# A change to a kernel

A Trainium2 kernel in Tile for eight cores. Each change is traced through the code before it is run; then its result is given, and at the end why.

## The inputs

From the reference program:

~~~python
kernel_name = 'mk_adaln_d1_jaxref_r8_c2e7fd'
_drawn_inputs = setup_float32
def setup_float32(seed: int=0):
    np.random.seed(seed)
    _w = jnp.asarray
    def _L0_attn_setup():
        import jax, jax.numpy as jnp
        import numpy as np
        B, L, C = (2, 512, 128)
        H, WIN = (16, 128)
        D = C // H
        key = jax.random.key(0)
        ks = jax.random.split(key, 9)
        s = 0.02
        return {'x': jax.random.normal(ks[0], (B, L, C), jnp.float32), 'wq': jax.random.normal(ks[1], (C, C), jnp.float32) * s, 'bq': jnp.zeros((C,), jnp.float32), 'wk': jax.random.normal(ks[2], (C, C), jnp.float32) * s, 'bk': jnp.zeros((C,), jnp.float32), 'wv': jax.random.normal(ks[3], (C, C), jnp.float32) * s, 'bv': jnp.zeros((C,), jnp.float32), 'wo': jax.random.normal(ks[4], (C, C), jnp.float32) * s, 'bo': jnp.zeros((C,), jnp.float32)}
    _L0_attn_in = _L0_attn_setup()
    def _L0_ffn_setup():
        import jax, jax.numpy as jnp
        import numpy as np
        W_SCALE = 0.02
        TOP_K = 2
        key = jax.random.key(0)
        ks = jax.random.split(key, 5)
        B, S, H, I, E = (2, 128, 128, 512, 8)
        return {'x': jax.random.normal(ks[0], (B, S, H), dtype=jnp.float32), 'gate': jax.random.normal(ks[1], (H, E), dtype=jnp.float32) * W_SCALE, 'experts_w1': jax.random.normal(ks[2], (E, H, I), dtype=jnp.float32) * W_SCALE, 'experts_w2': jax.random.normal(ks[3], (E, I, H), dtype=jnp.float32) * W_SCALE, 'experts_w3': jax.random.normal(ks[4], (E, H, I), dtype=jnp.float32) * W_SCALE}
    _L0_ffn_in = _L0_ffn_setup()
    _L0_c = _w((lambda *s: np.random.randn(*s).astype(np.float32) * 0.05)(8, 128))
    _L0_wmod = _w((lambda *s: np.random.randn(*s).astype(np.float32) * 0.05)(128, 6 * 128) * 128 ** (-0.5))
    _d = {'L0_attn_x': _L0_attn_in['x'], 'L0_attn_wq': _L0_attn_in['wq'], 'L0_attn_bq': _L0_attn_in['bq'], 'L0_attn_wk': _L0_attn_in['wk'], 'L0_attn_bk': _L0_attn_in['bk'], 'L0_attn_wv': _L0_attn_in['wv'], 'L0_attn_bv': _L0_attn_in['bv'], 'L0_attn_wo': _L0_attn_in['wo'], 'L0_attn_bo': _L0_attn_in['bo'], 'L0_ffn_gate': _L0_ffn_in['gate'], 'L0_ffn_experts_w1': _L0_ffn_in['experts_w1'], 'L0_ffn_experts_w2': _L0_ffn_in['experts_w2'], 'L0_ffn_experts_w3': _L0_ffn_in['experts_w3'], 'L0_c': _L0_c, 'L0_wmod': _L0_wmod}
    _x0 = _d['L0_attn_x']
    _d['L0_attn_x'] = jax.random.normal(jax.random.fold_in(jax.random.key(0), 1), (8, 256, 128), dtype=_x0.dtype)
    del _x0
    return _d
def setup_float32(seed=0):
    import zlib
    import numpy as np
    out = dict(_drawn_inputs(seed))
    spreads = {'L0_attn_bq': (0.0, 0.8),
     'L0_attn_bk': (0.0, 0.8),
     'L0_attn_bv': (0.0, 0.8),
     'L0_attn_bo': (0.0, 0.323)}
    factors = {'L0_attn_wq': 8.0,
     'L0_attn_wk': 8.0,
     'L0_attn_wv': 8.0,
     'L0_attn_wo': 8.0,
     'L0_ffn_gate': 8.0,
     'L0_ffn_experts_w1': 8.0,
     'L0_ffn_experts_w2': 8.0,
     'L0_ffn_experts_w3': 8.0}
    for name, (base, spread) in spreads.items():
        noise = np.random.default_rng([zlib.crc32(name.encode()), seed]).standard_normal(out[name].shape)
        drawn = base * np.exp(spread * noise) if base else spread * noise
        out[name] = jnp.asarray(drawn.astype(out[name].dtype))
    for name, factor in factors.items():
        out[name] = (out[name] * factor).astype(out[name].dtype)
    return out
def setup_inputs():
    return {k: jnp.asarray(v).astype(jnp.bfloat16) for k, v in setup_float32(0).items()}
~~~

## The kernel

This version passes the check below.

~~~python
from contextlib import ExitStack
import ml_dtypes
import numpy as np
import concourse.bass as bass
import concourse.tile as tile
from concourse import mybir
dt = mybir.dt
BF, F32 = dt.bfloat16, dt.float32
AF = mybir.ActivationFunctionType
OP = mybir.AluOpType
ALL = ("core_a", "core_b", "hbm")
NEG = -30000.0
def input_shard_spec():
    return {"L0_attn_x": (ALL, None, None), "L0_c": (ALL, None)}
C_ID, C_MJ, C_ON, C_MM, C_MA = 0, 128, 132, 260, 516
C_N = C_MA + 128
def _consts():
    t = np.zeros((128, C_N), np.float32)
    i = np.arange(128)
    t[:, C_ID:C_ID + 128] = np.eye(128)
    for j in range(4):
        t[:, C_ON + 32 * j + 8 * j:C_ON + 32 * j + 8 * j + 8] = 1.0
        t[:, C_MJ + j] = (i % 32) // 8 == j
    t[:, C_MM:C_MM + 128] = i[:, None] <= i[None, :]
    t[:, C_MM + 128:C_MM + 256] = i[:, None] >= i[None, :]
    t[:, C_MA:C_MA + 128] = np.where(i[:, None] >= i[None, :], 0.0, NEG)
    return t.astype(ml_dtypes.bfloat16)
def _counts():
    q = np.arange(256)
    r = np.concatenate([np.zeros(256), np.where(q < 128, 128 - q, q - 127)])
    return r[None].astype(ml_dtypes.bfloat16)
def kernel(tc: tile.TileContext, ins: dict, outs: list) -> None:
    nc = tc.nc
    V, S, G, T = nc.vector, nc.scalar, nc.gpsimd, nc.tensor
    out = outs[0]
    I = {k[3:]: v[:] for k, v in ins.items()}
    cdram = nc.inline_tensor(_consts(), name="ktable")
    ndram = nc.inline_tensor(_counts(), name="kcounts")
    with ExitStack() as st:
        sb = st.enter_context(tc.tile_pool(name="sb", bufs=1))
        pp = st.enter_context(tc.tile_pool(name="pp", bufs=1, space=bass.MemoryType.PSUM))
        def t_(name, shape, d=F32):
            return sb.tile(shape, d, name=name)
        def bank(name, shape):
            return pp.tile(shape, F32, name=name, tag="bank", bufs=7)
        every = [t_("every%d" % t, [128, 8, 128], BF) for t in range(2)]
        cc = st.enter_context(tc.collective(replica_groups=[list(range(8))], shared_outs=[e[:] for e in every], sems=2))
        st.enter_context(tc.manual_schedule())
        col = lambda a: a.rearrange("(k o) -> k o", o=1)
        row = lambda a: a.rearrange("(o k) -> o k", o=1)
        xi = t_("xi", [128, 2, 128], BF)
        nc.sync.dma_start(xi[:], I["attn_x"].rearrange("b (p t) c -> p (b t) c", t=2))
        ccol = t_("ccol", [128, 1], BF)
        nc.sync.dma_start(ccol[:], I["c"].rearrange("o k -> k o"))
        wmod = t_("wmod", [128, 768], BF)
        nc.sync.dma_start(wmod[:], I["wmod"])
        kt = t_("kt", [128, C_N], BF)
        nc.sync.dma_start(kt[:], cdram[:, :])
        wqkv = t_("wqkv", [128, 4, 128], BF)
        for i, n in enumerate(("wk", "wq", "wv")):
            nc.sync.dma_start(wqkv[:, i], I["attn_" + n])
        bcol = t_("bcol", [128, 2], BF)
        for i, n in enumerate(("bk", "bq")):
            nc.sync.dma_start(bcol[:, i:i + 1], col(I["attn_" + n]))
        bvrow = t_("bvrow", [1, 128], BF)
        nc.sync.dma_start(bvrow[:], row(I["attn_bv"]))
        cnt = t_("cnt", [1, 512], BF)
        nc.sync.dma_start(cnt[:], ndram[:, :])
        bocol = t_("bocol", [128, 1], BF)
        nc.sync.dma_start(bocol[:], col(I["attn_bo"]))
        nc.sync.dma_start(wqkv[:, 3], I["attn_wo"])
        xs = t_("xs", [128, 2, 128], BF)
        nc.sync.dma_start(xs[:], I["attn_x"].rearrange("b (t p) c -> p (b t) c", t=2))
        gate = t_("gate", [128, 8], BF)
        nc.sync.dma_start(gate[:], I["ffn_gate"])
        w1 = t_("w1", [128, 8, 512], BF)
        w3 = t_("w3", [128, 8, 512], BF)
        w2 = t_("w2", [128, 8, 4, 128], BF)
        for e in range(0, 8, 4):
            r = slice(e, e + 4)
            nc.sync.dma_start(w2[:, r], I["ffn_experts_w2"][r].rearrange("e (p q) h -> p e q h", q=4))
            nc.sync.dma_start(w1[:, r], I["ffn_experts_w1"][r].rearrange("e h i -> h e i"))
            nc.sync.dma_start(w3[:, r], I["ffn_experts_w3"][r].rearrange("e h i -> h e i"))
        warm = t_("warm", [128, 512], BF)
        V.memset(warm[:], 0.0)
        mhalf = t_("mhalf", [128, 2])
        V.memset(mhalf[:], -0.5)
        onesr = t_("onesr", [1, 256], BF)
        V.memset(onesr[:], 1.0)
        ones32 = t_("ones32", [128, 128])
        G.memset(ones32[:], 1.0)
        vm = t_("vm", [128, 2, 4 * 136], BF)
        G.memset(vm[:], 0.0)
        io = t_("io", [128, 8])
        G.iota(io[:], pattern=[[1, 8]], base=0, channel_multiplier=0, allow_small_or_imprecise_dtypes=True)
        pnd = pp.tile([128, 2, 256], F32, name="pnd", tag="nd", bufs=1)
        def dummy(n, w=256):
            for _ in range(n):
                T.matmul(pnd[:].rearrange("p a q -> p (a q)")[:, 0:w], lhsT=warm[:, 0:128], rhs=warm[:, 0:w], start=True, stop=True)
        dummy(16)
        def stats(srcs, mv):
            s6 = t_("s6", [128, len(srcs), 6])
            for k, src in enumerate(srcs):
                V.bn_stats(s6[:, k], src)
            for k in range(len(srcs)):
                V.bn_aggr(mv[:, k], s6[:, k])
        def rsqrt(mv, n):
            rs = t_("rs", [128, n])
            V.tensor_scalar(out=rs[:], in0=mv[:, 0:n, 1], scalar1=1e-5, scalar2=None, op0=OP.add)
            G.tensor_tensor(out=rs[:], in0=rs[:], in1=mhalf[:, 0:n], op=OP.pow)
            return rs
        def normed(src, mv, k, rs):
            hn = t_("hn", [128, 128])
            V.tensor_scalar(out=hn[:], in0=src, scalar1=mv[:, k, 0:1], scalar2=rs[:, k:k + 1], op0=OP.subtract, op1=OP.mult)
            return hn
        sb_tile = sb.tile
        uid = [0]
        def t_(name, shape, d=F32):
            uid[0] += 1
            return sb_tile(shape, d, name="%s_%d" % (name, uid[0]))
        mv1 = t_("mv1", [128, 2, 2])
        stats([xi[:, t] for t in range(2)], mv1)
        rs1 = rsqrt(mv1, 2)
        th = t_("th", [128, 1])
        S.activation(th[:], ccol[:], AF.Tanh, scale=0.5)
        scf = t_("scf", [128, 1])
        c2 = t_("c2", [128, 1])
        V.tensor_scalar(out=c2[:], in0=ccol[:], scalar1=0.5, scalar2=None, op0=OP.mult)
        V.scalar_tensor_tensor(out=scf[:], in0=th[:], scalar=1.0, in1=c2[:], op0=OP.add, op1=OP.mult)
        sch = t_("sch", [128, 2], BF)
        V.tensor_copy(out=sch[:, 0:1], in_=scf[:])
        V.tensor_tensor(out=sch[:, 1:2], in0=scf[:], in1=sch[:, 0:1], op=OP.subtract)
        pm = bank("pm", [128, 6])
        for i in range(6):
            for s in range(2):
                T.matmul(pm[:, i:i + 1], lhsT=wmod[:, 128 * i:128 * i + 128], rhs=sch[:, s:s + 1], start=s == 0, stop=s == 1)
        dummy(3)
        hn1 = [normed(xi[:, t], mv1, t, rs1) for t in range(2)]
        mod = t_("mod", [128, 6])
        V.tensor_copy(out=mod[:], in_=pm[:])
        V.tensor_scalar(out=mod[:, 1::3], in0=mod[:, 1::3], scalar1=1.0, scalar2=None, op0=OP.add)
        idf = t_("idf", [128, 128])
        S.copy(idf[:], kt[:, C_ID:C_ID + 128])
        wf = t_("wf", [128, 3, 128])
        for i in range(3):
            S.copy(wf[:, i], wqkv[:, i])
        mj = t_("mj", [128, 4])
        S.mul(mj[:], kt[:, C_MJ:C_MJ + 4], float(1.0 / np.sqrt(8.0)))
        bqk = t_("bqk", [128, 2])
        S.copy(bqk[:], bcol[:])
        hT = t_("hT", [128, 256])
        kT = t_("kT", [128, 256])
        qm = t_("qm", [128, 4, 256])
        pts = [bank("pt", [128, 128]) for t in range(2)]
        for t in range(2):
            T.transpose(pts[t][:], hn1[t][:], idf[:])
        for t in range(2):
            V.tensor_scalar(out=hT[:].rearrange("c (p t) -> c t p", t=2)[:, t], in0=pts[t][:], scalar1=mod[:, 1:2], scalar2=mod[:, 0:1],
                            op0=OP.mult, op1=OP.add)
        dummy(3, 512)
        pk = bank("pk", [128, 256])
        T.matmul(pk[:], lhsT=wf[:, 0], rhs=hT[:], start=True, stop=True)
        S.activation(kT[:], pk[:], AF.Identity, bias=bqk[:, 0:1])
        pqs = []
        for t in range(2):
            pq = bank("pq", [128, 128])
            T.matmul(pq[:], lhsT=wf[:, 1], rhs=hT[:, 128 * t:128 * t + 128], start=True, stop=True)
            pqs.append(pq)
        dummy(3, 512)
        def qmask(t, lo, hi):
            n = hi - lo
            V.scalar_tensor_tensor(out=qm[:, :, 128 * t + lo:128 * t + hi],
                                   in0=pqs[t][:, lo:hi].rearrange("c (o q) -> c o q", o=1).to_broadcast([128, 4, n]),
                                   scalar=bqk[:, 1:2], in1=mj[:].rearrange("c (j o) -> c j o", o=1).to_broadcast([128, 4, n]),
                                   op0=OP.add, op1=OP.mult)
        qmask(0, 0, 64)
        qmask(0, 64, 128)
        qmask(1, 0, 128)
        ex = t_("ex", [128, 4, 4, 2, 4, 64], BF)
        rden = t_("rden", [128, 256])
        aT = t_("aT", [128, 256])
        def score(w):
            qb = w // 2
            r = slice(64 * w, 64 * w + 64)
            tl = [bank("ps", [128, 2, 4, 64]) for g in range(4)]
            for kb in (qb, 1 - qb):
                for g in range(4):
                    pr = slice(32 * g, 32 * g + 32)
                    T.matmul(tl[g][:, kb], lhsT=kT[pr, 128 * kb:128 * kb + 128], rhs=qm[pr, :, r], start=True, stop=w < 3 or kb == qb,
                             skip_group_check=True)
            if w == 3:
                for g in range(4):
                    T.matmul(tl[g][:, 0], lhsT=kt[:, C_ID:C_ID + 128],
                             rhs=kt[:, C_MA + 64:C_MA + 128].rearrange("p (o q) -> p o q", o=1).to_broadcast([128, 4, 64]),
                             start=False, stop=True, skip_group_check=True)
            return tl
        def exps(w, tl):
            for g in range(4):
                S.activation(ex[:, w, g], tl[g][:], AF.Exp)
            if w < 3:
                kb = 1 - w // 2
                e = ex[:, w, :, kb]
                V.tensor_tensor(out=e, in0=e, in1=kt[:, C_MM + 64 * w:C_MM + 64 * w + 64].rearrange("p (a b q) -> p a b q", a=1, b=1)
                                .to_broadcast([128, 4, 4, 64]), op=OP.mult)
        def av(w):
            r = slice(64 * w, 64 * w + 64)
            for kb in (w // 2, 1 - w // 2):
                for j in range(4):
                    for k in range(2):
                        for g in range(4):
                            lh = vm[:, kb, 128 * j + 32 * g:128 * j + 32 * g + 32] if k == 0 else kt[:, C_ON + 32 * j:C_ON + 32 * j + 32]
                            T.matmul(pnd[32 * g:32 * g + 32, k, r], lhsT=lh, rhs=ex[:, w, g, kb, j], start=False,
                                     stop=kb == 1 - w // 2 and j == 3, skip_group_check=True)
            V.reciprocal(rden[:, r], pnd[:, 1, r])
            V.tensor_tensor(out=aT[:, r], in0=pnd[:, 0, r], in1=rden[:, r], op=OP.mult)
        tl0 = score(0)
        for kb in range(2):
            pv = bank("pv", [128, 128])
            T.matmul(pv[:], lhsT=hT[:, 128 * kb:128 * kb + 128], rhs=wf[:, 2], start=True, stop=False)
            T.matmul(pv[:], lhsT=onesr[:, 0:128], rhs=bvrow[:], start=False, stop=True)
            V.tensor_copy(
                out=vm[:, kb].rearrange("p (j x) -> p j x", x=136)[:, :, 0:128].rearrange("p j (g y) -> p j g y", y=32)[:, :, :, 0:8],
                in_=pv[:].rearrange("p (g j d) -> p j g d", g=4, j=4))
        T.matmul(pnd[:].rearrange("p a q -> p (a q)"), lhsT=onesr[:, 0:128], rhs=cnt[:], start=True, stop=False, skip_group_check=True)
        gc = t_("gc", [128, 3])
        sg2 = t_("sg2", [128, 2])
        ga2 = mod[:, 2::3]
        V.tensor_scalar(out=sg2[:], in0=ga2, scalar1=0.0, scalar2=2.0, op0=OP.is_ge, op1=OP.mult)
        V.tensor_scalar(out=sg2[:], in0=sg2[:], scalar1=1.0, scalar2=None, op0=OP.subtract)
        V.tensor_tensor(out=gc[:, 0:2], in0=ga2, in1=sg2[:], op=OP.mult)
        V.scalar_tensor_tensor(out=gc[:, 0:2], in0=gc[:, 0:2], scalar=0.25, in1=sg2[:], op0=OP.max, op1=OP.mult)
        V.tensor_tensor(out=gc[:, 2:3], in0=gc[:, 0:1], in1=bocol[:], op=OP.mult)
        dg = t_("dg", [128, 3, 128])
        for i in range(3):
            V.tensor_scalar(out=dg[:, i], in0=idf[:], scalar1=gc[:, i:i + 1], scalar2=None, op0=OP.mult)
        pg = bank("pg", [128, 3, 128])
        T.matmul(pg[:].rearrange("p a c -> p (a c)"), lhsT=ones32[:], rhs=dg[:].rearrange("p a c -> p (a c)"), start=True, stop=True)
        gg = t_("gg", [128, 3, 128])
        V.tensor_copy(out=gg[:], in_=pg[:])
        gbb = t_("gbb", [128, 128], BF)
        G.tensor_copy(out=gbb[:], in_=gg[:, 1])
        wog = t_("wog", [128, 128])
        G.tensor_tensor(out=wog[:], in0=wqkv[:, 3], in1=gg[:, 0], op=OP.mult)
        xb = t_("xb", [128, 2, 128])
        G.tensor_tensor(out=xb[:, 0], in0=xs[:, 0], in1=gg[:, 2], op=OP.add)
        G.tensor_tensor(out=xb[:, 1], in0=xs[:, 1], in1=gg[:, 2], op=OP.add)
        gatef = t_("gatef", [128, 8])
        G.tensor_copy(out=gatef[:], in_=gate[:])
        w2g = t_("w2g", [128, 8, 4, 128], BF)
        def scale_w2(e):
            for h in range(2):
                r = slice(2 * h, 2 * h + 2)
                G.tensor_tensor(out=w2g[:, e, r], in0=w2[:, e, r],
                                in1=gbb[:].rearrange("p (o c) -> p o c", o=1).to_broadcast([128, 2, 128]), op=OP.mult)
        h2b = [t_("h2b", [128, 128], BF) for t in range(2)]
        h2f = [t_("h2f", [128, 128]) for t in range(2)]
        x2 = [t_("x2", [128, 128]) for t in range(2)]
        rwt = [t_("rwt", [128, 8]) for t in range(2)]
        def proj(t):
            py = bank("py", [128, 128])
            T.matmul(py[:], lhsT=aT[:, 128 * t:128 * t + 128], rhs=wog[:], start=True, stop=True)
            V.tensor_tensor(out=x2[t][:], in0=py[:], in1=xb[:, t], op=OP.add)
            mv = t_("mv", [128, 1, 2])
            stats([x2[t][:]], mv)
            return mv, rsqrt(mv, 1)
        def norm2(t, mv, rs):
            hn = normed(x2[t][:], mv, 0, rs)
            pt = bank("pt", [128, 128])
            T.transpose(pt[:], hn[:], idf[:])
            V.tensor_scalar(out=h2b[t][:], in0=pt[:], scalar1=mod[:, 4:5], scalar2=mod[:, 3:4], op0=OP.mult, op1=OP.add)
            V.tensor_scalar(out=h2f[t][:], in0=pt[:], scalar1=mod[:, 4:5], scalar2=mod[:, 3:4], op0=OP.mult, op1=OP.add)
        def route_a(t):
            pl = bank("pl", [128, 8])
            lg, mx, mi = t_("lg", [128, 8]), t_("mx", [128, 8]), t_("mi", [128, 8], dt.uint32)
            dm, mif = t_("dm", [128, 1]), t_("mif", [128, 2])
            T.matmul(pl[:], lhsT=h2f[t][:], rhs=gatef[:], start=True, stop=True)
            V.tensor_copy(out=lg[:], in_=pl[:])
            V.max(mx[:], lg[:])
            V.tensor_tensor(out=dm[:], in0=mx[:, 1:2], in1=mx[:, 0:1], op=OP.subtract)
            V.max_index(mi[:], mx[:], lg[:])
            V.tensor_copy(out=mif[:], in_=mi[:, 0:2])
            return dm, mif
        def route_b(t, dm, mif):
            tw, rw = t_("tw", [128, 2]), t_("rw", [128, 8])
            S.activation(dm[:], dm[:], AF.Tanh, scale=0.5)
            V.tensor_scalar(out=tw[:, 0:1], in0=dm[:], scalar1=-0.5, scalar2=0.5, op0=OP.mult, op1=OP.add)
            V.tensor_scalar(out=tw[:, 1:2], in0=dm[:], scalar1=0.5, scalar2=0.5, op0=OP.mult, op1=OP.add)
            V.tensor_scalar(out=rw[:], in0=io[:], scalar1=mif[:, 0:1], scalar2=tw[:, 0:1], op0=OP.is_equal, op1=OP.mult)
            V.tensor_scalar(out=rwt[t][:], in0=io[:], scalar1=mif[:, 1:2], scalar2=tw[:, 1:2], op0=OP.is_equal, op1=OP.mult)
            V.tensor_tensor(out=rwt[t][:], in0=rwt[t][:], in1=rw[:], op=OP.add)
        res = [t_("res", [128, 128], BF) for t in range(2)]
        hid = {}
        def up_pe(t, e):
            ps = [bank("pu", [128, 4, 128]) for _ in range(2)]
            for p, w in zip(ps, (w1, w3)):
                for q in range(4):
                    T.matmul(p[:, q], lhsT=w[:, e].rearrange("h (p q) -> h q p", q=4)[:, q], rhs=h2b[t][:], start=True, stop=True)
            return ps
        def act(t, e, ps):
            sg = sb.tile([128, 4, 128], BF, name="sg", tag="sg", bufs=3)
            h = sb.tile([128, 4, 128], BF, name="hid", tag="hid", bufs=3)
            S.activation(sg[:], ps[0][:], AF.Silu)
            V.tensor_tensor(out=h[:], in0=sg[:], in1=ps[1][:], op=OP.mult)
            hid[t, e] = h
        def down(t, e):
            po = bank("po", [128, 128])
            for q in range(4):
                T.matmul(po[:], lhsT=hid[t, e][:, q], rhs=w2g[:, e, q], start=q == 0, stop=q == 3)
            if e >= 6:
                V.scalar_tensor_tensor(out=res[t][:] if e == 7 else x2[t][:], in0=po[:], scalar=rwt[t][:, e:e + 1], in1=x2[t][:], op0=OP.mult, op1=OP.add)
                return
            eo = sb.tile([128, 128], F32, name="eo", tag="eo", bufs=3)
            S.activation(eo[:], po[:], AF.Copy, scale=rwt[t][:, e:e + 1])
            G.tensor_tensor(out=x2[t][:], in0=eo[:], in1=x2[t][:], op=OP.add)
        exps(0, tl0)
        tl1 = score(1)
        av(0)
        exps(1, tl1)
        scale_w2(0)
        tl2 = score(2)
        av(1)
        scale_w2(1)
        scale_w2(2)
        st0 = proj(0)
        exps(2, tl2)
        tl3 = score(3)
        norm2(0, *st0)
        scale_w2(3)
        scale_w2(4)
        r0 = route_a(0)
        ups = {0: up_pe(0, 0)}
        exps(3, tl3)
        av(2)
        route_b(0, *r0)
        tb = t_("tb", [1, 1])
        S.activation(tb[:], ex[0:1, 3, 3, 1, 3, 63:64], AF.Silu)
        av(3)
        ups[1] = up_pe(0, 1)
        act(0, 0, ups[0])
        st1 = proj(1)
        scale_w2(5)
        act(0, 1, ups[1])
        ups[2] = up_pe(0, 2)
        down(0, 0)
        norm2(1, *st1)
        scale_w2(6)
        act(0, 2, ups[2])
        ups[3] = up_pe(0, 3)
        down(0, 1)
        r1 = route_a(1)
        scale_w2(7)
        act(0, 3, ups[3])
        route_b(1, *r1)
        seq = [(t, e) for t in range(2) for e in range(8)]
        def send(t):
            inc = cc.remote_dma_broadcast_einops(every[t][:], res[t][:], remote_sem=cc.sems[t], repeat="R p f -> S p R f")
            return inc
        incs = []
        for n in range(4, 16):
            u = up_pe(*seq[n])
            down(*seq[n - 2])
            if seq[n - 2] == (0, 7):
                incs.append(send(0))
            act(*seq[n], u)
        down(*seq[14])
        down(*seq[15])
        incs.append(send(1))
        for t in range(2):
            cc.wait_inc(cc.sems[t], incs[t], acquire=[every[t][:]])
            nc.sync.dma_start(out[:, 128 * t:128 * t + 128].rearrange("b p h -> p b h"), every[t][:])
~~~

## The check

Each version is built for the chip and then run in the instruction-level simulator with its race detector on. The run must end, and the outputs must be finite and agree with the reference within bounds. A version can fail by a data race, a semaphore race, a deadlock, NaN or inf, wrong values, a read of memory that it has not written, or a refusal by the build. The simulator fills memory that was never written with NaN and refuses most reads of bytes that still belong to an earlier tile. Tile gives a tile its slot at its first write; tiles of one tag take their slots in the order in which the code first writes them, while other ready work may be reordered; a deadlock over slots is found when the kernel is built.

## Change 1, to the kernel above

~~~diff
--- before.py
+++ after.py
@@ -9,11 +9,9 @@
 AF = mybir.ActivationFunctionType
 OP = mybir.AluOpType
 ALL = ("core_a", "core_b", "hbm")
-NEG = -30000.0
 def input_shard_spec():
     return {"L0_attn_x": (ALL, None, None), "L0_c": (ALL, None)}
-C_ID, C_MJ, C_ON, C_MM, C_MA = 0, 128, 132, 260, 516
-C_N = C_MA + 128
+C_ID, C_MJ, C_ON, C_MM, C_N = 0, 128, 132, 260, 516
 def _consts():
     t = np.zeros((128, C_N), np.float32)
     i = np.arange(128)
@@ -23,7 +21,7 @@
         t[:, C_MJ + j] = (i % 32) // 8 == j
     t[:, C_MM:C_MM + 128] = i[:, None] <= i[None, :]
     t[:, C_MM + 128:C_MM + 256] = i[:, None] >= i[None, :]
-    t[:, C_MA:C_MA + 128] = np.where(i[:, None] >= i[None, :], 0.0, NEG)
+    t[64:, C_MM:C_MM + 64] = t[64:, C_MM + 192:C_MM + 256]
     return t.astype(ml_dtypes.bfloat16)
 def _counts():
     q = np.arange(256)
@@ -134,7 +132,6 @@
         for i in range(6):
             for s in range(2):
                 T.matmul(pm[:, i:i + 1], lhsT=wmod[:, 128 * i:128 * i + 128], rhs=sch[:, s:s + 1], start=s == 0, stop=s == 1)
-        dummy(3)
         hn1 = [normed(xi[:, t], mv1, t, rs1) for t in range(2)]
         mod = t_("mod", [128, 6])
         V.tensor_copy(out=mod[:], in_=pm[:])
@@ -154,87 +151,127 @@
         pts = [bank("pt", [128, 128]) for t in range(2)]
         for t in range(2):
             T.transpose(pts[t][:], hn1[t][:], idf[:])
-        for t in range(2):
-            V.tensor_scalar(out=hT[:].rearrange("c (p t) -> c t p", t=2)[:, t], in0=pts[t][:], scalar1=mod[:, 1:2], scalar2=mod[:, 0:1],
-                            op0=OP.mult, op1=OP.add)
-        dummy(3, 512)
-        pk = bank("pk", [128, 256])
-        T.matmul(pk[:], lhsT=wf[:, 0], rhs=hT[:], start=True, stop=True)
-        S.activation(kT[:], pk[:], AF.Identity, bias=bqk[:, 0:1])
-        pqs = []
-        for t in range(2):
-            pq = bank("pq", [128, 128])
-            T.matmul(pq[:], lhsT=wf[:, 1], rhs=hT[:, 128 * t:128 * t + 128], start=True, stop=True)
-            pqs.append(pq)
-        dummy(3, 512)
+        hTv = hT[:].rearrange("c (p t) -> c t p", t=2)
+        V.tensor_scalar(out=hTv[:, 0], in0=pts[0][:], scalar1=mod[:, 1:2], scalar2=mod[:, 0:1], op0=OP.mult, op1=OP.add)
+        S.activation(hTv[:, 1], pts[1][:], AF.Identity, scale=mod[:, 1:2], bias=mod[:, 0:1])
+        dummy(2, 512)
+        pqs, pks = [None, None], [None, None]
+        def proj_in(i, t):
+            p = bank("pi", [128, 128])
+            T.matmul(p[:], lhsT=wf[:, i], rhs=hT[:, 128 * t:128 * t + 128], start=True, stop=True)
+            (pks, pqs)[i][t] = p
+        def kcopy(t):
+            S.activation(kT[:, 128 * t:128 * t + 128], pks[t][:], AF.Identity, bias=bqk[:, 0:1])
         def qmask(t, lo, hi):
             n = hi - lo
             V.scalar_tensor_tensor(out=qm[:, :, 128 * t + lo:128 * t + hi],
                                    in0=pqs[t][:, lo:hi].rearrange("c (o q) -> c o q", o=1).to_broadcast([128, 4, n]),
                                    scalar=bqk[:, 1:2], in1=mj[:].rearrange("c (j o) -> c j o", o=1).to_broadcast([128, 4, n]),
                                    op0=OP.add, op1=OP.mult)
-        qmask(0, 0, 64)
+        proj_in(0, 0)
+        kcopy(0)
+        proj_in(1, 0)
         qmask(0, 64, 128)
-        qmask(1, 0, 128)
+        proj_in(0, 1)
+        kcopy(1)
+        proj_in(1, 1)
+        dummy(2, 512)
+        gc = t_("gc", [128, 3])
+        sg2 = t_("sg2", [128, 2])
+        ga2 = mod[:, 2::3]
+        def gates():
+            V.tensor_scalar(out=sg2[:], in0=ga2, scalar1=0.0, scalar2=2.0, op0=OP.is_ge, op1=OP.mult)
+            V.tensor_scalar(out=sg2[:], in0=sg2[:], scalar1=1.0, scalar2=None, op0=OP.subtract)
+            V.tensor_tensor(out=gc[:, 0:2], in0=ga2, in1=sg2[:], op=OP.mult)
+            V.scalar_tensor_tensor(out=gc[:, 0:2], in0=gc[:, 0:2], scalar=0.25, in1=sg2[:], op0=OP.max, op1=OP.mult)
+            V.tensor_tensor(out=gc[:, 2:3], in0=gc[:, 0:1], in1=bocol[:], op=OP.mult)
         ex = t_("ex", [128, 4, 4, 2, 4, 64], BF)
         rden = t_("rden", [128, 256])
         aT = t_("aT", [128, 256])
+        QR = [slice(64 * w, 64 * w + 64) for w in range(4)]
         def score(w):
             qb = w // 2
-            r = slice(64 * w, 64 * w + 64)
-            tl = [bank("ps", [128, 2, 4, 64]) for g in range(4)]
-            for kb in (qb, 1 - qb):
+            if w == 3:
+                tl = [bank("ps", [128, 2, 4, 64]) for _ in range(2)]
                 for g in range(4):
                     pr = slice(32 * g, 32 * g + 32)
-                    T.matmul(tl[g][:, kb], lhsT=kT[pr, 128 * kb:128 * kb + 128], rhs=qm[pr, :, r], start=True, stop=w < 3 or kb == qb,
+                    T.matmul(tl[g % 2][:, g // 2], lhsT=kT[pr, 128:256], rhs=qm[pr, :, QR[3]], start=True, stop=True, skip_group_check=True)
+                return tl
+            tl = [bank("ps", [128, 2, 4, 64]) for g in range(4)]
+            for g in range(4):
+                pr = slice(32 * g, 32 * g + 32)
+                T.matmul(tl[g][:, 0], lhsT=kT[pr, 128 * qb:128 * qb + 128], rhs=qm[pr, :, QR[w]], start=True, stop=True,
+                         skip_group_check=True)
+            for g in range(4):
+                pr = slice(32 * g, 32 * g + 32)
+                if w == 0:
+                    T.matmul(tl[g][0:64, 1], lhsT=kT[pr, 128:192], rhs=qm[pr, :, QR[0]], start=True, stop=True, skip_group_check=True,
+                             tile_position=(32 * g, 0))
+                    T.matmul(tl[g][64:128, 1], lhsT=kT[pr, 64:128], rhs=qm[pr, :, QR[3]], start=True, stop=True, skip_group_check=True,
+                             tile_position=(32 * g, 64))
+                else:
+                    kb = 1 - qb
+                    T.matmul(tl[g][:, 1], lhsT=kT[pr, 128 * kb:128 * kb + 128], rhs=qm[pr, :, QR[w]], start=True, stop=True,
                              skip_group_check=True)
-            if w == 3:
-                for g in range(4):
-                    T.matmul(tl[g][:, 0], lhsT=kt[:, C_ID:C_ID + 128],
-                             rhs=kt[:, C_MA + 64:C_MA + 128].rearrange("p (o q) -> p o q", o=1).to_broadcast([128, 4, 64]),
-                             start=False, stop=True, skip_group_check=True)
             return tl
         def exps(w, tl):
+            if w == 3:
+                for a in range(2):
+                    S.activation(ex[:, 3, a::2, 0].rearrange("p g j q -> p g (j q)"), tl[a][:].rearrange("p g j q -> p g (j q)"), AF.Exp)
+                return
             for g in range(4):
                 S.activation(ex[:, w, g], tl[g][:], AF.Exp)
-            if w < 3:
-                kb = 1 - w // 2
-                e = ex[:, w, :, kb]
-                V.tensor_tensor(out=e, in0=e, in1=kt[:, C_MM + 64 * w:C_MM + 64 * w + 64].rearrange("p (a b q) -> p a b q", a=1, b=1)
-                                .to_broadcast([128, 4, 4, 64]), op=OP.mult)
+        def mask(w):
+            e = ex[:, w, :, 1]
+            V.tensor_tensor(out=e, in0=e, in1=kt[:, C_MM + 64 * w:C_MM + 64 * w + 64].rearrange("p (a b q) -> p a b q", a=1, b=1)
+                            .to_broadcast([128, 4, 4, 64]), op=OP.mult)
         def av(w):
-            r = slice(64 * w, 64 * w + 64)
-            for kb in (w // 2, 1 - w // 2):
+            r = QR[w]
+            qb = w // 2
+            terms = [(slice(0, 128), qb, w, 0)]
+            if w == 0:
+                terms.append((slice(0, 64), 1, 0, 1))
+            elif w == 3:
+                terms.insert(0, (slice(64, 128), 0, 0, 1))
+            else:
+                terms.append((slice(0, 128), 1 - qb, w, 1))
+            for n, (kp, kb, qw, sl) in enumerate(terms):
                 for j in range(4):
                     for k in range(2):
                         for g in range(4):
-                            lh = vm[:, kb, 128 * j + 32 * g:128 * j + 32 * g + 32] if k == 0 else kt[:, C_ON + 32 * j:C_ON + 32 * j + 32]
-                            T.matmul(pnd[32 * g:32 * g + 32, k, r], lhsT=lh, rhs=ex[:, w, g, kb, j], start=False,
-                                     stop=kb == 1 - w // 2 and j == 3, skip_group_check=True)
+                            lh = vm[kp, kb, 128 * j + 32 * g:128 * j + 32 * g + 32] if k == 0 else kt[kp, C_ON + 32 * j:C_ON + 32 * j + 32]
+                            T.matmul(pnd[32 * g:32 * g + 32, k, r], lhsT=lh, rhs=ex[kp, qw, g, sl, j], start=False,
+                                     stop=n == 1 and j == 3, skip_group_check=True, tile_position=(kp.start, 32 * g))
+        def norm_a(w):
+            r = QR[w]
             V.reciprocal(rden[:, r], pnd[:, 1, r])
             V.tensor_tensor(out=aT[:, r], in0=pnd[:, 0, r], in1=rden[:, r], op=OP.mult)
-        tl0 = score(0)
-        for kb in range(2):
+        def value(kb):
             pv = bank("pv", [128, 128])
             T.matmul(pv[:], lhsT=hT[:, 128 * kb:128 * kb + 128], rhs=wf[:, 2], start=True, stop=False)
             T.matmul(pv[:], lhsT=onesr[:, 0:128], rhs=bvrow[:], start=False, stop=True)
             V.tensor_copy(
                 out=vm[:, kb].rearrange("p (j x) -> p j x", x=136)[:, :, 0:128].rearrange("p j (g y) -> p j g y", y=32)[:, :, :, 0:8],
                 in_=pv[:].rearrange("p (g j d) -> p j g d", g=4, j=4))
+        tlA = score(1)
+        exps(1, tlA)
+        qmask(0, 0, 64)
+        qmask(1, 64, 128)
+        value(0)
+        value(1)
         T.matmul(pnd[:].rearrange("p a q -> p (a q)"), lhsT=onesr[:, 0:128], rhs=cnt[:], start=True, stop=False, skip_group_check=True)
-        gc = t_("gc", [128, 3])
-        sg2 = t_("sg2", [128, 2])
-        ga2 = mod[:, 2::3]
-        V.tensor_scalar(out=sg2[:], in0=ga2, scalar1=0.0, scalar2=2.0, op0=OP.is_ge, op1=OP.mult)
-        V.tensor_scalar(out=sg2[:], in0=sg2[:], scalar1=1.0, scalar2=None, op0=OP.subtract)
-        V.tensor_tensor(out=gc[:, 0:2], in0=ga2, in1=sg2[:], op=OP.mult)
-        V.scalar_tensor_tensor(out=gc[:, 0:2], in0=gc[:, 0:2], scalar=0.25, in1=sg2[:], op0=OP.max, op1=OP.mult)
-        V.tensor_tensor(out=gc[:, 2:3], in0=gc[:, 0:1], in1=bocol[:], op=OP.mult)
+        tlB = score(0)
+        qmask(1, 0, 64)
+        gates()
         dg = t_("dg", [128, 3, 128])
         for i in range(3):
-            V.tensor_scalar(out=dg[:, i], in0=idf[:], scalar1=gc[:, i:i + 1], scalar2=None, op0=OP.mult)
+            G.tensor_scalar(out=dg[:, i], in0=idf[:], scalar1=gc[:, i:i + 1], scalar2=None, op0=OP.mult)
+        exps(0, tlB)
+        mask(1)
+        av(1)
         pg = bank("pg", [128, 3, 128])
         T.matmul(pg[:].rearrange("p a c -> p (a c)"), lhsT=ones32[:], rhs=dg[:].rearrange("p a c -> p (a c)"), start=True, stop=True)
+        norm_a(1)
         gg = t_("gg", [128, 3, 128])
         V.tensor_copy(out=gg[:], in_=pg[:])
         gbb = t_("gbb", [128, 128], BF)
@@ -246,11 +283,11 @@
         G.tensor_tensor(out=xb[:, 1], in0=xs[:, 1], in1=gg[:, 2], op=OP.add)
         gatef = t_("gatef", [128, 8])
         G.tensor_copy(out=gatef[:], in_=gate[:])
-        w2g = t_("w2g", [128, 8, 4, 128], BF)
+        w2g = t_("w2g", [128, 2, 4, 128], BF)
         def scale_w2(e):
             for h in range(2):
                 r = slice(2 * h, 2 * h + 2)
-                G.tensor_tensor(out=w2g[:, e, r], in0=w2[:, e, r],
+                G.tensor_tensor(out=w2g[:, e - 6, r], in0=w2[:, e, r],
                                 in1=gbb[:].rearrange("p (o c) -> p o c", o=1).to_broadcast([128, 2, 128]), op=OP.mult)
         h2b = [t_("h2b", [128, 128], BF) for t in range(2)]
         h2f = [t_("h2f", [128, 128]) for t in range(2)]
@@ -302,47 +339,49 @@
             S.activation(sg[:], ps[0][:], AF.Silu)
             V.tensor_tensor(out=h[:], in0=sg[:], in1=ps[1][:], op=OP.mult)
             hid[t, e] = h
+        acc = [t_("acc", [128, 128]) for t in range(2)]
         def down(t, e):
             po = bank("po", [128, 128])
             for q in range(4):
-                T.matmul(po[:], lhsT=hid[t, e][:, q], rhs=w2g[:, e, q], start=q == 0, stop=q == 3)
+                T.matmul(po[:], lhsT=hid[t, e][:, q], rhs=w2g[:, e - 6, q] if e >= 6 else w2[:, e, q], start=q == 0, stop=q == 3)
             if e >= 6:
                 V.scalar_tensor_tensor(out=res[t][:] if e == 7 else x2[t][:], in0=po[:], scalar=rwt[t][:, e:e + 1], in1=x2[t][:], op0=OP.mult, op1=OP.add)
                 return
+            if e == 0:
+                S.activation(acc[t][:], po[:], AF.Copy, scale=rwt[t][:, e:e + 1])
+                return
             eo = sb.tile([128, 128], F32, name="eo", tag="eo", bufs=3)
             S.activation(eo[:], po[:], AF.Copy, scale=rwt[t][:, e:e + 1])
-            G.tensor_tensor(out=x2[t][:], in0=eo[:], in1=x2[t][:], op=OP.add)
-        exps(0, tl0)
-        tl1 = score(1)
+            G.tensor_tensor(out=acc[t][:], in0=eo[:], in1=acc[t][:], op=OP.add)
+            if e == 5:
+                G.tensor_tensor(out=acc[t][:], in0=acc[t][:], in1=gg[:, 1], op=OP.mult)
+                G.tensor_tensor(out=x2[t][:], in0=acc[t][:], in1=x2[t][:], op=OP.add)
+        tlC = score(2)
+        exps(2, tlC)
+        mask(0)
         av(0)
-        exps(1, tl1)
-        scale_w2(0)
-        tl2 = score(2)
-        av(1)
-        scale_w2(1)
-        scale_w2(2)
+        norm_a(0)
+        tlD = score(3)
+        exps(3, tlD)
         st0 = proj(0)
-        exps(2, tl2)
-        tl3 = score(3)
+        tb = t_("tb", [1, 1])
+        S.activation(tb[:], ex[0:1, 3, 3, 0, 3, 63:64], AF.Silu)
+        mask(2)
+        av(2)
+        av(3)
         norm2(0, *st0)
-        scale_w2(3)
-        scale_w2(4)
+        norm_a(2)
+        ups = {0: up_pe(0, 0)}
+        norm_a(3)
         r0 = route_a(0)
-        ups = {0: up_pe(0, 0)}
-        exps(3, tl3)
-        av(2)
-        route_b(0, *r0)
-        tb = t_("tb", [1, 1])
-        S.activation(tb[:], ex[0:1, 3, 3, 1, 3, 63:64], AF.Silu)
-        av(3)
+        st1 = proj(1)
         ups[1] = up_pe(0, 1)
         act(0, 0, ups[0])
-        st1 = proj(1)
-        scale_w2(5)
+        route_b(0, *r0)
         act(0, 1, ups[1])
+        norm2(1, *st1)
         ups[2] = up_pe(0, 2)
         down(0, 0)
-        norm2(1, *st1)
         scale_w2(6)
         act(0, 2, ups[2])
         ups[3] = up_pe(0, 3)
~~~

### Trace

1. The diff, hunk by hunk.
   - Constants: `C_MA` and `NEG` go, `C_N` becomes 516, and rows 64 up of mask columns 0..63 are replaced.
   - `dummy(3)` after `pm` goes.
   - `hT` is split between `V` and `S`. `pk`/`pq` become four `pi` tiles of tag "bank" (7 slots).
   - `score`/`exps` are reshaped; window 3 uses two banks. `mask`, `norm_a`, `value` and `gates` are split out, and `av` gets row slices and tile positions.
   - `dg` moves to `G`. `w2g` shrinks to 2 experts, and `acc` is new.
   - The main order is rewritten: windows 1, 0, 2, 3.

2. Mask table. Is the shared slot masked rightly? For window 0, key block 1, the old rule was `i <= q` with q in 0..63, so only rows 0..63 can be live. For window 3, key block 0, it was `i >= j` with j in 64..127, so only rows 64..127 can be live. The table line copies `t[64:, C_MM + 192:C_MM + 256]`, which is `i >= j` for j = 64..127, into rows 64 up of columns 0..63. `mask(0)` uses those columns over `ex[:, 0, :, 1]`. The old -30000 gave exp of 0, so the product form is equal. `mask(1)` reads columns 64..127 and `mask(2)` columns 128..191, both unaltered. No use of `C_MA` is left.

3. `hT`. `S.activation(hTv[:, 1], ..., scale=mod[:, 1:2], bias=mod[:, 0:1])` has pointer operands in SBUF and a PSUM input, which ScalarE accepts. `V` writes the even columns and `S` the odd ones. All 256 columns are written before `proj_in` reads them.

4. Query and key coverage.
   - `score(1)` reads `qm` columns 64..127, written by `qmask(0, 64, 128)`, and both halves of `kT`, written by `kcopy(0)` and `kcopy(1)`.
   - `score(0)` reads columns 0..63 and 192..255, written by `qmask(0, 0, 64)` and `qmask(1, 64, 128)`, both earlier in the code.
   - `score(2)` reads 128..191, written by `qmask(1, 0, 64)`.
   - `score(3)` reads 192..255 and `kT[pr, 128:256]`.

5. Slots of "bank". Can `score(0)` wait on `pqs[1]`, whose last reader `qmask(1, 0, 64)` is coded after it? At that point `pqs[1]` holds one slot. The four tiles of `score(1)` are released by `exps(1)`, and `pv` by its copies. Six slots can therefore be free for four tiles. Even if the held slot were wanted, that `qmask` needs only `pqs[1]`, `bqk`, `mj` and, in `V`'s fixed order, the `V` instructions coded before it, none of which needs `score(0)`, so there is no cycle. For `score(1)`, `pm`, both `pt` and both key tiles are released earlier, giving five for four. Later, `score(2)` takes four, `score(3)` two and `py` one, all fitting once `exps(2)` has run.

6. `pnd`. The last `dummy` precedes the count matmul, whose `start=True` covers all 512 columns of the bank. Every `av` matmul has `start=False`, so it adds. The order is `av(1)`, then `norm_a(1)`, then `av(0)`, and so on; PE writes against `V` reads in one tensor are serialized by Tile's bank dependency.
   - `av(0)`: the first term is keys 0..127, the second `vm[0:64, 1]` with `ex[0:64, 0, g, 1, j]`, keys 128..191.
   - `av(3)`: `vm[64:128, 0]` with `ex[64:128, 0, g, 1, j]`, keys 64..127, then `ex[:, 3, g, 0, j]` with block 1.
   - `tile_position=(kp.start, 32 * g)` agrees with operand starts 0 or 64 and output starts 32g.

   Do different row tiles meet in this bank? The 64-row matmuls of `av(0)` (rows 0..63) and of `av(3)` (rows 64..127) have the 128-row matmuls of `av(2)` between them, which use every row. They do not overlap each other.

7. `score(0)`. For g = 0 the writes are `tl[0][:, 0]`, then `tl[0][0:64, 1]` at (0, 0), then `tl[0][64:128, 1]` at (0, 64). All three come from row tile 0, and the last two lie in different column tiles, so in different quadrants. For g = 3 they come from row 96 into `tl[3]`. Each row tile has its own bank. `exps(0)` reads all 512 columns, all written.

8. `score(3)`. The line is `T.matmul(tl[g % 2][:, g // 2], lhsT=kT[pr, 128:256], rhs=qm[pr, :, QR[3]], ...)` with `pr = slice(32 * g, 32 * g + 32)`.
   - g = 0: rows 0..31, `tl[0]`, columns 0..255.
   - g = 1: rows 32..63, `tl[1]`, columns 0..255.
   - g = 2: rows 64..95, `tl[0]`, columns 256..511.
   - g = 3: rows 96..127, `tl[1]`, columns 256..511.

   A tile of [128, 2, 4, 64] float32 is 2048 bytes per partition, one bank. So g = 0 and g = 2 write one bank, in all four quadrants, from two different row tiles, and g = 1 and g = 3 do the same. Does anything order them? Both are TensorE instructions, so only queue order applies. The Trainium skill's TensorE page says matmuls in distinct row groups run concurrently, starting about 4 ns apart, whereas 256 columns take over 100 ns to stream. Program-order completion does not separate their write streams. One interposed matmul, g = 1, sits in another row group and holds nothing back. No semaphore lies between g = 0 and g = 2, since nothing reads `tl[0]` in between. The disjoint columns do not help: the Trainium skill's PSUM page says two TensorE writes from different row tiles of one tiling mode into one bank and quadrant raise the collision, and that software must order them. The earlier code gave each g its own tile; here that separation is gone. The finding is a PSUM bank conflict.

9. `exps(3)`. `ex[:, 3, a::2, 0]` selects g = a and a + 2, matching `tl[a][:, 0]` and `tl[a][:, 1]`. `ex[:, 3, :, 1]` is never written, but `tb` now reads slot 0 and `av(3)` never reads slot 1 of window 3.

10. Gates and `dg`. `gates()` writes `gc` before the three `G.tensor_scalar`; their operands are in SBUF. `pg` follows, then `gg`, `wog` and `xb` before `proj(0)`. `norm_a(1)` and `norm_a(0)` fill `aT` 0..127 before `proj(0)`; `norm_a(2)` and `norm_a(3)` precede `proj(1)`.

11. Experts. For e < 6, `w2` is used raw and `acc` is multiplied by `gg[:, 1]` at e = 5, equal in value to scaling the weights. At e = 0, `S` writes `acc[t]` before any `G` add. `w2g[:, e - 6]` has index 0 or 1; `scale_w2(6)` and `scale_w2(7)` remain and precede `down(0, 6)`. The add to `x2` at e = 5 precedes `V`'s use at e = 6.

12. Weighing. Arithmetic, coverage, slots and later stages close. The one open fault is step 8: two pairs of concurrent row tiles write one bank, with no ordering that Tile adds. Its visibility depends on the race detector modelling row-tile concurrency; the printed lines do not settle that. The forecast is a bank conflict at `score(3)`, the first to be met.

Verdict before the run: it fails with a data race (chance of passing: 36 in 100).

### Result

The version failed with a data race.

~~~text
concourse.bass_interp.WorkerRaceCondition: Worker process crashed during simulation: 1 (exit code 1), 2 (exit code 1), 3 (exit code 1), 4 (exit code 1), 5 (exit code 1), 6 (exit code 1), 7 (exit code 1), 8 (exit code 1)
Worker 1 raised bass_rust.PsumBankConflict: PSUM bank conflict (core 0): PE WRITE(ps_481) and the earlier PE WRITE(ps_481) both use PSUM bank 6, partitions 0-31, and nothing orders them: the earlier instruction is PE instruction #364 and engine PE is only synchronized with PE instructions through #227. PSUM collision: two Tensor Engine matmuls from different row tiles (stationary operands at SBUF partitions 0 and 64, tiling mode 32x128) write the same PSUM bank quadrant (partitions 0-127 and 0-127) without ordering. The PE array runs different row tiles of one tiling mode concurrently; on trn2 [cut]
Prior Instruction I-483 :  PE Matmult out=[dt.float32@ps_481_set:[[512, 128], [1, 256]]] in=[dt.float32@qm_17_221_set+192:[[1024, 32], [256, 4], [1, 64]], dt.float32@kT_16_220_set+128:[[256, 32], [1, 128]]] start_tensor_calc=True stop_tensor_calc=True tile_size=(32, 128) tile_position=(0, 0)  layer=timed_kernel
Current Instruction I-485 :  PE Matmult out=[dt.float32@ps_481_set+256:[[512, 128], [1, 256]]] in=[dt.float32@qm_17_221_set+65728:[[1024, 32], [256, 4], [1, 64]], dt.float32@kT_16_220_set+16512:[[256, 32], [1, 128]]] start_tensor_calc=True stop_tensor_calc=True tile_size=(32, 128) tile_position=(64, 0)  update:S[PE_88]+=3 layer=timed_kernel
Prior Instruction Traceback:
File "kernel.py", line 364, in kernel
tlD = score(3)
File "kernel.py", line 198, in score
T.matmul(tl[g % 2][:, g // 2], lhsT=kT[pr, 128:256], rhs=qm[pr, :, QR[3]], start=True, stop=True, skip_group_check=True)
~~~

## Trying a fix

Step 8 found it: instructions I-483 and I-485 are g = 0 and g = 2 of `score(3)`, operands at partitions 0 and 64, both in `ps_481`, bank 6; g = 1 and g = 3 pair likewise. Each g needs its own bank, as the other windows have.

~~~diff
--- before.py
+++ after.py
@@ -193,8 +193,8 @@
             qb = w // 2
             if w == 3:
-                tl = [bank("ps", [128, 2, 4, 64]) for _ in range(2)]
+                tl = [bank("ps", [128, 4, 64]) for _ in range(4)]
                 for g in range(4):
                     pr = slice(32 * g, 32 * g + 32)
-                    T.matmul(tl[g % 2][:, g // 2], lhsT=kT[pr, 128:256], rhs=qm[pr, :, QR[3]], start=True, stop=True, skip_group_check=True)
+                    T.matmul(tl[g][:], lhsT=kT[pr, 128:256], rhs=qm[pr, :, QR[3]], start=True, stop=True, skip_group_check=True)
                 return tl
             tl = [bank("ps", [128, 2, 4, 64]) for g in range(4)]
@@ -217,6 +217,6 @@
         def exps(w, tl):
             if w == 3:
-                for a in range(2):
-                    S.activation(ex[:, 3, a::2, 0].rearrange("p g j q -> p g (j q)"), tl[a][:].rearrange("p g j q -> p g (j q)"), AF.Exp)
+                for g in range(4):
+                    S.activation(ex[:, 3, g, 0], tl[g][:], AF.Exp)
                 return
             for g in range(4):
~~~

Four tiles put the four row tiles of window 3 in four banks, and `exps(3)` reads each whole tile into slot 0. The tag "bank" now lends four slots of seven instead of two; `exps(2)` has released its four and `py` needs one, so no cycle appears. In `pnd`, the half-row writes of `av(0)` and `av(3)` are separated by the reads of `norm_a(0)`, for which `av(2)` waits. A hidden fault after `score(3)` is the remaining risk. Chance of passing: 85 in 100.

The patched version passed the check.

The pass confirms that the four matmuls of window 3 no longer meet in a bank and that no fault hidden behind `score(3)` shows in the simulator; the patched version was not run on a chip. The patch cures the fault by separation, with no ordering between the row tiles. It can add a wait for a slot: `score(2)` holds four of the seven slots of "bank", so the fourth tile of window 3 needs one that `exps(2)` has released, where two tiles would fit beside those four. It gives up the packing of window 3 into two banks and its two wide activations, which become four.

## Why change 1 failed

The rule that decides the case is on the Trainium skill's PSUM page: matmuls from different row tiles of one tiling mode may not write one bank and quadrant at once unless software orders them, and disjoint columns do not help. Before the change `score` gave each g a tile of a whole bank, so no two of the four 32-row tiles shared one.

The hazard is real on trn2: that page measured error 1004 at four or more fp32 columns per matmul, and here there are 256. This kernel was not run on one.

The trace in hindsight. Step 8 decided it: it named the pairs, the shared 2048-byte bank and the missing order before the run. Its figure of over 100 ns recounts as 256 / 2.4 = 107 ns.

Step 11 is false in "equal in value to scaling the weights". The earlier code rounded the gate to bfloat16 in `gbb` and the product again in `w2g`; the new code multiplies `acc` by float32 `gg[:, 1]`. The two agree only up to rounding. Step 6's "and so on" is also wrong about the order: after `norm_a(0)` the code issues `av(2)` and `av(3)` before `norm_a(2)` and `norm_a(3)`. What separates the half-row matmuls of `av(0)` from those of `av(3)` is the wait of `av(2)` for the reads of `norm_a(0)`, so the step's conclusion stands.

The result settles step 12's doubt: the detector does model row-tile concurrency. No second fault was named, and the patched version's pass agrees with the closed steps as far as the simulator goes.

To carry over. When a change packs several matmuls of K = 32 or K = 64 into fewer PSUM tiles, list for each bank the start partitions of the stationary operands; two different row tiles of one tiling mode in one bank and quadrant need an ordering between them, even on disjoint columns.
